# A change to a kernel

A Trainium2 kernel in Tile for eight cores. Each change is traced through the code before it is run; then its result is given, and at the end why.

## The inputs

From the reference program:

~~~python
kernel_name = 'mk_seq_preln_d1_jaxref_r8_f909ba'
_drawn_inputs = setup_float32
def setup_float32(seed: int=0):
    np.random.seed(seed)
    _w = jnp.asarray
    def _L0_attn_setup():
        import jax, jax.numpy as jnp
        import numpy as np
        D_MODEL = 128
        N_HEADS = 16
        D_K = D_MODEL // N_HEADS
        B, S = (4, 256)
        key = jax.random.key(0)
        ks = jax.random.split(key, 9)
        sc = 1.0 / np.sqrt(D_MODEL)
        return {'x': jax.random.normal(ks[0], (B, S, D_MODEL), dtype=jnp.float32), 'Wq': jax.random.normal(ks[1], (D_MODEL, D_MODEL), dtype=jnp.float32) * sc, 'bq': jax.random.normal(ks[2], (D_MODEL,), dtype=jnp.float32) * 0.02, 'Wk': jax.random.normal(ks[3], (D_MODEL, D_MODEL), dtype=jnp.float32) * sc, 'bk': jax.random.normal(ks[4], (D_MODEL,), dtype=jnp.float32) * 0.02, 'Wv': jax.random.normal(ks[5], (D_MODEL, D_MODEL), dtype=jnp.float32) * sc, 'bv': jax.random.normal(ks[6], (D_MODEL,), dtype=jnp.float32) * 0.02, 'Wo': jax.random.normal(ks[7], (D_MODEL, D_MODEL), dtype=jnp.float32) * sc, 'bo': jax.random.normal(ks[8], (D_MODEL,), dtype=jnp.float32) * 0.02}
    _L0_attn_in = _L0_attn_setup()
    def _L0_ffn_setup():
        import jax, jax.numpy as jnp
        import numpy as np
        B, S, D, F, E = (8, 128, 128, 512, 8)
        EPS = 1e-05
        key = jax.random.key(0)
        ks = jax.random.split(key, 4)
        s = 0.02
        return {'input_features': jax.random.normal(ks[0], (B, S, D), jnp.float32), 'centroids': jax.random.normal(ks[1], (E, D), jnp.float32) * 0.1, 'ln_g': jnp.ones((E, D), jnp.float32), 'ln_b': jnp.zeros((E, D), jnp.float32), 'w1': jax.random.normal(ks[2], (E, D, F), jnp.float32) * s, 'b1': jnp.zeros((E, F), jnp.float32), 'w2': jax.random.normal(ks[3], (E, F, D), jnp.float32) * s, 'b2': jnp.zeros((E, D), jnp.float32)}
    _L0_ffn_in = _L0_ffn_setup()
    _d = {'L0_attn_x': _L0_attn_in['x'], 'L0_attn_Wq': _L0_attn_in['Wq'], 'L0_attn_bq': _L0_attn_in['bq'], 'L0_attn_Wk': _L0_attn_in['Wk'], 'L0_attn_bk': _L0_attn_in['bk'], 'L0_attn_Wv': _L0_attn_in['Wv'], 'L0_attn_bv': _L0_attn_in['bv'], 'L0_attn_Wo': _L0_attn_in['Wo'], 'L0_attn_bo': _L0_attn_in['bo'], 'L0_ffn_centroids': _L0_ffn_in['centroids'], 'L0_ffn_ln_g': _L0_ffn_in['ln_g'], 'L0_ffn_ln_b': _L0_ffn_in['ln_b'], 'L0_ffn_w1': _L0_ffn_in['w1'], 'L0_ffn_b1': _L0_ffn_in['b1'], 'L0_ffn_w2': _L0_ffn_in['w2'], 'L0_ffn_b2': _L0_ffn_in['b2']}
    _x0 = _d['L0_attn_x']
    _d['L0_attn_x'] = jax.random.normal(jax.random.fold_in(jax.random.key(0), 1), (4, 1024, 128), dtype=_x0.dtype)
    del _x0
    return _d
def setup_float32(seed=0):
    import zlib
    import numpy as np
    out = dict(_drawn_inputs(seed))
    spreads = {'L0_ffn_ln_g': (1.0, 0.6),
     'L0_ffn_ln_b': (0.0, 2.0),
     'L0_ffn_b1': (0.0, 0.638),
     'L0_ffn_b2': (0.0, 0.1)}
    factors = {'L0_attn_bq': 21.886, 'L0_attn_bk': 64.0}
    for name, (base, spread) in spreads.items():
        noise = np.random.default_rng([zlib.crc32(name.encode()), seed]).standard_normal(out[name].shape)
        drawn = base * np.exp(spread * noise) if base else spread * noise
        out[name] = jnp.asarray(drawn.astype(out[name].dtype))
    for name, factor in factors.items():
        out[name] = (out[name] * factor).astype(out[name].dtype)
    return out
def setup_inputs():
    return {k: jnp.asarray(v).astype(jnp.bfloat16) for k, v in setup_float32(0).items()}
~~~

## The kernel

This version passes the check below. Lines that stand in the diff are not repeated here, as marked.

~~~python
import math
from concourse import mybir
import concourse.bass as bass
from concourse.masks import make_identity
F32 = mybir.dt.float32
BF = mybir.dt.bfloat16
AF = mybir.ActivationFunctionType
# ... lines 8 to 14 stand in the diff
def kernel(tc, ins, outs):
    nc = tc.nc
    out = outs[0]
# ... lines 18 to 134 stand in the diff
            evac_bias(QT[:, g, :], ps[:], bcol[:, g:g + 1], eng)
        def proj_k(g, hf, pool, tag, eng):
# ... lines 137 to 153 stand in the diff
            ss = [scp.tile([128, 2, 512], F32, tag="s", name="s") for _ in range(2)]
            for u in range(4):
                for j in range(4):
                    kt = hf * 4 + u
                    nc.tensor.matmul(
                        ss[j // 2][:, j % 2, u * 128:(u + 1) * 128],
                        KT[32 * j:32 * j + 32, g, kt * 128:(kt + 1) * 128],
                        QT[32 * j:32 * j + 32, g, t * 128:(t + 1) * 128],
                        start=True, stop=True,
                    )
            ps = []
            for s in ss:
                p = pp.tile([128, 2, 512], BF, tag="p", name="p")
                nc.scalar.activation(p[:], s[:], AF.Exp, scale=sc_scale)
                ps.append(p)
            return ps
        cur = {}
        obs = {}
        def pv(r, ps):
            t, g, hf = r // 8, (r // 2) % 4, r % 2
            if hf == 0:
                cur["o"] = pvp.tile([128, 128], F32, tag="o", name="o")
            o = cur["o"]
            for u in range(4):
                for j in range(4):
                    nc.tensor.matmul(
                        o[32 * j:32 * j + 32, :], vaug[:, hf * 4 + u, 4 * g + j, :],
                        ps[j // 2][:, j % 2, u * 128:(u + 1) * 128],
                        start=(hf == 0 and u == 0), stop=(hf == 1 and u == 3),
                    )
            if hf == 1:
                ot = wk.tile([128, 4, 32], F32, tag="ot", name="ot")
                nc.vector.transpose(ot[:].rearrange("p a d -> p (a d)"), o[:])
                rc = wk.tile([128, 4], F32, tag="rc", name="rc")
                nc.vector.reciprocal(rc[:], ot[:, :, 8])
                on = wk.tile([128, 4, 32], BF, tag="on", name="on")
                nc.vector.tensor_tensor(on[:], ot[:], rc[:].unsqueeze(2).to_broadcast([128, 4, 32]), op=OP.mult)
                ob = wk.tile([128, 128], BF, tag=f"ob{g}", name="ob")
                nc.vector.transpose(ob[:], on[:].rearrange("p a d -> p (a d)"))
                obs[(t, g)] = ob
        def setup_slices():
# ... lines 195 to 224 stand in the diff
                nc.vector.tensor_tensor(x1[:], ps[:], xt[:, t, :], op=OP.add)
                s6 = wk.tile([128, 6], F32, tag="s6", name="s6")
                nc.vector.bn_stats(s6[:], x1[:])
                m2 = wk.tile([128, 2], F32, tag="m2", name="m2")
                nc.vector.bn_aggr(m2[:], s6[:])
# ... lines 230 to 268 stand in the diff
                i8 = wk.tile([128, 8], mybir.dt.uint32, tag="i8", name="i8")
# ... lines 270 to 357 stand in the diff
~~~

## The check

Each version is built for the chip and then run in the instruction-level simulator with its race detector on. The run must end, and the outputs must be finite and agree with the reference within bounds. A version can fail by a data race, a semaphore race, a deadlock, NaN or inf, wrong values, a read of memory that it has not written, or a refusal by the build. The simulator fills memory that was never written with NaN and refuses most reads of bytes that still belong to an earlier tile. Tile gives a tile its slot at its first write; tiles of one tag take their slots in the order in which the code first writes them, while other ready work may be reordered; a deadlock over slots is found when the kernel is built.

## Change 1, to the kernel above

~~~diff
--- before.py
+++ after.py
@@ -8,7 +8,6 @@
 OP = mybir.AluOpType
 ET = mybir.EngineType
 EPS = 1e-5
-BIG = 1e30
 NE = 8
 def input_shard_spec():
     return {"L0_attn_x": (("core_a", "core_b"), None, None)}
@@ -18,117 +17,121 @@
     x_in = ins["L0_attn_x"]
     with (
         tc.sbuf_pool(name="cst", bufs=1) as cst,
-        tc.sbuf_pool(name="pp", bufs=6) as pp,
+        tc.sbuf_pool(name="pp", bufs=8) as pp,
         tc.sbuf_pool(name="wk", bufs=2) as wk,
         tc.psum_pool(name="sc", bufs=3) as scp,
         tc.psum_pool(name="pv", bufs=1) as pvp,
         tc.psum_pool(name="ms", bufs=1) as msp,
     ):
-        nc.scalar.preload_act_table_set("natural_log_exp_and_others")
         pid = nc.sync.partition_id()
         half = pid % 2
         xt = cst.tile([128, 8, 128], BF, name="xt")
-        nc.sync.dma_start(out=xt[:, 0:4, :], in_=x_in[0, bass.ds(half * 512, 512), :].rearrange("(p t) d -> p t d", t=4))
-        nc.sync.dma_start(out=xt[:, 4:8, :], in_=x_in[0, bass.ds(512 - half * 512, 512), :].rearrange("(p t) d -> p t d", t=4))
-        wraw = {}
-        for n in ("Wq", "Wk", "Wv"):
-            wraw[n] = cst.tile([128, 128], BF, name="raw" + n)
-            nc.scalar.dma_start(out=wraw[n][:], in_=ins["L0_attn_" + n][:, :])
+        wraw = {n: cst.tile([128, 128], BF, name="raw" + n) for n in ("Wq", "Wk", "Wv")}
         brow = cst.tile([1, 2, 16, 32], BF, name="brow")
         nc.vector.memset(brow[:], 0.0)
         nc.vector.memset(brow[:, 1, :, 8:9], 1.0)
+        for n in ("Wk", "Wq"):
+            nc.scalar.dma_start(out=wraw[n][:], in_=ins["L0_attn_" + n][:, :])
+        nc.scalar.dma_start(out=brow[:, 1, :, 0:8], in_=ins["L0_attn_bk"][:].rearrange("(o h d) -> o h d", o=1, d=8))
         nc.scalar.dma_start(out=brow[:, 0, :, 0:8], in_=ins["L0_attn_bq"][:].rearrange("(o h d) -> o h d", o=1, d=8))
-        nc.scalar.dma_start(out=brow[:, 1, :, 0:8], in_=ins["L0_attn_bk"][:].rearrange("(o h d) -> o h d", o=1, d=8))
+        nc.scalar.dma_start(out=wraw["Wv"][:], in_=ins["L0_attn_Wv"][:, :])
         bvb = cst.tile([128, 16, 8], BF, name="bvb")
         nc.scalar.dma_start(out=bvb[:].rearrange("p h d -> p (h d)"), in_=ins["L0_attn_bv"][:].partition_broadcast(128))
+        nc.sync.dma_start(out=xt[:, 0:4, :], in_=x_in[0, bass.ds(half * 512, 512), :].rearrange("(p t) d -> p t d", t=4))
+        nc.sync.dma_start(out=xt[:, 4:8, :], in_=x_in[0, bass.ds(512 - half * 512, 512), :].rearrange("(p t) d -> p t d", t=4))
+        nc.scalar.preload_act_table_set("natural_log_exp_and_others")
+        wqp = cst.tile([128, 16, 32], BF, name="wqp")
+        wkp = cst.tile([128, 16, 32], BF, name="wkp")
+        nc.vector.memset(wkp[:].bitcast(F32), 0.0)
+        nc.vector.memset(wqp[:].bitcast(F32), 0.0)
+        epst = cst.tile([128, 1], F32, name="epst")
+        nc.vector.memset(epst[:], EPS)
+        mhalf = cst.tile([128, 4], F32, name="mhalf")
+        nc.gpsimd.memset(mhalf[:], -0.5)
+        one1 = cst.tile([1, 1], BF, name="one1")
+        nc.vector.memset(one1[:], 1.0)
         ident = cst.tile([128, 128], BF, name="ident")
         make_identity(nc, ident[:])
-        identf = cst.tile([128, 128], F32, name="identf")
-        nc.gpsimd.tensor_copy(identf[:], ident[:])
-        one1 = cst.tile([1, 1], BF, name="one1")
-        nc.vector.memset(one1[:], 1.0)
-        epst = cst.tile([128, 1], F32, name="epst")
-        nc.vector.memset(epst[:], EPS)
-        wqp = cst.tile([128, 16, 32], BF, name="wqp")
-        wkp = cst.tile([128, 16, 32], BF, name="wkp")
-        nc.vector.memset(wqp[:].bitcast(F32), 0.0)
-        nc.vector.memset(wkp[:].bitcast(F32), 0.0)
-        nc.vector.tensor_copy(wqp[:, :, 0:8], wraw["Wq"][:].rearrange("p (h d) -> p h d", d=8))
-        nc.vector.tensor_copy(wkp[:, :, 0:8], wraw["Wk"][:].rearrange("p (h d) -> p h d", d=8))
         vaug = cst.tile([128, 8, 16, 32], BF, name="vaug")
         nc.gpsimd.memset(vaug[:], 1.0)
         wop = cst.tile([128, 4, 128], BF, name="wop")
         nc.gpsimd.memset(wop[:], 0.0)
+        gbc = cst.tile([128, 128], BF, name="gbc")
+        nc.gpsimd.memset(gbc[:], 0.0)
+        nc.sync.dma_start(out=gbc[0:8, :], in_=ins["L0_ffn_ln_g"][:, :])
+        nc.sync.dma_start(out=gbc[32:40, :], in_=ins["L0_ffn_ln_b"][:, :])
+        nc.sync.dma_start(out=gbc[64:72, :], in_=ins["L0_ffn_centroids"][:, :])
+        b1r = cst.tile([8, 512], BF, name="b1r")
+        nc.sync.dma_start(out=b1r[:], in_=ins["L0_ffn_b1"][:, :])
+        w1 = cst.tile([128, NE, 512], BF, name="w1")
+        w2 = cst.tile([128, 4, NE, 128], BF, name="w2")
+        for e in range(0, NE, 2):
+            nc.sync.dma_start(out=w1[:, e:e + 2, :], in_=ins["L0_ffn_w1"][e:e + 2, :, :].rearrange("e d f -> d e f"))
         for j in range(4):
             nc.sync.dma_start(
                 out=wop[32 * j:32 * j + 8, :, :],
                 in_=ins["L0_attn_Wo"][:, :].rearrange("(g j d) m -> j d g m", g=4, j=4)[j],
             )
         nc.sync.dma_start(out=wop[8:9, 0, :], in_=ins["L0_attn_bo"][:].rearrange("(o m) -> o m", o=1))
-        w1 = cst.tile([128, NE, 512], BF, name="w1")
-        w2 = cst.tile([128, NE, 4, 128], BF, name="w2")
-        nc.sync.dma_start(out=w1[:], in_=ins["L0_ffn_w1"][:, :, :].rearrange("e d f -> d e f"))
-        nc.sync.dma_start(out=w2[:], in_=ins["L0_ffn_w2"][:, :, :].rearrange("e (t f) m -> f e t m", t=4))
-        gbc = cst.tile([128, 128], BF, name="gbc")
-        nc.gpsimd.memset(gbc[:], 0.0)
-        nc.sync.dma_start(out=gbc[0:8, :], in_=ins["L0_ffn_ln_g"][:, :])
-        nc.sync.dma_start(out=gbc[32:40, :], in_=ins["L0_ffn_ln_b"][:, :])
-        nc.sync.dma_start(out=gbc[64:72, :], in_=ins["L0_ffn_centroids"][:, :])
-        b1r = cst.tile([9, 512], BF, name="b1r")
-        nc.gpsimd.memset(b1r[:], 1.0)
-        nc.sync.dma_start(out=b1r[0:8, :], in_=ins["L0_ffn_b1"][:, :])
-        b2p = cst.tile([128, 128], BF, name="b2p")
-        nc.gpsimd.memset(b2p[:], 0.0)
-        nc.sync.dma_start(out=b2p[0:8, :], in_=ins["L0_ffn_b2"][:, :])
+        b2bc = cst.tile([128, NE, 128], BF, name="b2bc")
+        nc.sync.dma_start(out=b2bc[:].rearrange("p e m -> p (e m)"), in_=ins["L0_ffn_b2"][:, :].rearrange("e m -> (e m)").partition_broadcast(128))
+        for f in range(4):
+            nc.sync.dma_start(out=w2[:, f], in_=ins["L0_ffn_w2"][:, f * 128:(f + 1) * 128, :].rearrange("e f m -> f e m"))
         iota8 = cst.tile([128, 8], F32, name="iota8")
         nc.gpsimd.iota(iota8[:], pattern=[[1, 8]], base=0, channel_multiplier=0, allow_small_or_imprecise_dtypes=True)
-        sel9 = cst.tile([9, 8, 8], BF, name="sel9")
-        nc.gpsimd.memset(sel9[:], 1.0)
-        nc.gpsimd.affine_select(out=sel9[:], in_=sel9[:], compare_op=OP.is_equal, fill=0.0, base=0, pattern=[[1, 8], [-1, 8]], channel_multiplier=0)
-        sel8 = cst.tile([8, 8, 8], BF, name="sel8")
-        nc.gpsimd.affine_select(out=sel8[:], in_=sel9[0:8], compare_op=OP.is_equal, fill=0.0, base=0, pattern=[[-1, 8], [0, 8]], channel_multiplier=1)
-        selb = cst.tile([1, 8, 8], BF, name="selb")
-        nc.vector.tensor_scalar(selb[:], sel9[0:1], BIG, -BIG, op0=OP.mult, op1=OP.add)
-        ones1 = cst.tile([1, 512], BF, name="ones1")
-        nc.vector.memset(ones1[:], 1.0)
-        b1all = cst.tile([128, NE, 512], BF, name="b1all")
-        nc.gpsimd.memset(b1all[:], 0.0)
+        identf = cst.tile([128, 128], F32, name="identf")
+        nc.gpsimd.tensor_copy(identf[:], ident[:])
+        ident3 = cst.tile([128, 128], BF, name="ident3")
+        lastr = cst.tile([128, 1], F32, name="lastr")
+        nc.gpsimd.tensor_copy(lastr[:], ident[:, 127:128])
+        nc.gpsimd.tensor_scalar(ident3[:], ident[:], lastr[:], None, op0=OP.subtract)
+        nc.gpsimd.memset(ident3[:, 127:128], 0.0)
+        selc = cst.tile([8, 8, 128], BF, name="selc")
+        nc.gpsimd.memset(selc[:], 0.0)
+        nc.gpsimd.tensor_copy(selc[:, :, 127:128].rearrange("k e o -> k (e o)"), ident[0:8, 0:8])
+        mln = cst.tile([128, NE, 128], BF, name="mln")
         w1p = cst.tile([128, NE, 512], BF, name="w1p")
-        gT = cst.tile([128, 8], F32, name="gT")
-        bT = cst.tile([128, 8, 8], BF, name="bT")
-        nc.gpsimd.memset(bT[:], 0.0)
-        cT = cst.tile([128, 8], F32, name="cT")
-        ohp = [cst.tile([128, 128], BF, name=f"ohp{t}") for t in range(4)]
-        for t in range(4):
-            nc.gpsimd.memset(ohp[t][:], 0.0)
+        gT = cst.tile([128, 72], F32, name="gT")
         xT = cst.tile([128, 1024], BF, name="xT")
         QT = cst.tile([128, 4, 512], BF, name="QT")
         KT = cst.tile([128, 4, 1024], BF, name="KT")
         bcol = cst.tile([128, 8], F32, name="bcol")
+        xnb = [cst.tile([128, 128], BF, name=f"xnb{i}") for i in range(2)]
+        for i in range(2):
+            nc.gpsimd.memset(xnb[i][:, 127:128], 1.0)
         st = cst.tile([128, 8, 6], F32, name="st")
         mv = cst.tile([128, 8, 2], F32, name="mv")
-        lnv = cst.tile([128, 8], F32, name="lnv")
         rstd = cst.tile([128, 8], F32, name="rstd")
         xh = cst.tile([128, 8, 128], BF, name="xh")
-        bp = msp.tile([128, 8], F32, tag="m", name="bp")
-        for i in range(8):
-            nc.tensor.matmul(bp[:, i:i + 1], brow[:].rearrange("o a h d -> o (a h d)")[:, i * 128:(i + 1) * 128], one1[:], start=(i == 0), stop=True, skip_group_check=True)
-        nc.vector.tensor_copy(bcol[:], bp[:])
+        def prep_w(dst, n):
+            nc.vector.tensor_copy(dst[:, :, 0:8], wraw[n][:].rearrange("p (h d) -> p h d", d=8))
         def ln_half(hf):
             sl = slice(hf * 4, hf * 4 + 4)
             for t in range(hf * 4, hf * 4 + 4):
                 nc.vector.bn_stats(st[:, t, :], xt[:, t, :])
                 nc.vector.bn_aggr(mv[:, t, :], st[:, t, :])
-            nc.scalar.activation(lnv[:, sl], mv[:, sl, 1], AF.Ln, bias=epst[:])
-            nc.scalar.activation(rstd[:, sl], lnv[:, sl], AF.Exp, scale=-0.5)
+            if hf == 0:
+                nc.scalar.activation(rstd[:, sl], mv[:, sl, 1], AF.Ln, bias=epst[:])
+                nc.scalar.activation(rstd[:, sl], rstd[:, sl], AF.Exp, scale=-0.5)
+            else:
+                nc.gpsimd.tensor_scalar(rstd[:, sl], mv[:, sl, 1], EPS, None, op0=OP.add)
+                nc.gpsimd.tensor_tensor(rstd[:, sl], rstd[:, sl], mhalf[:], op=OP.pow)
             for t in range(hf * 4, hf * 4 + 4):
                 nc.vector.tensor_scalar(xh[:, t, :], xt[:, t, :], mv[:, t, 0:1], rstd[:, t:t + 1], op0=OP.subtract, op1=OP.mult)
-            tp = scp.tile([128, 512], BF, tag="s", name="tp")
+            if hf == 0:
+                tp = scp.tile([128, 512], BF, tag="s", name="tp")
+            else:
+                tp = msp.tile([128, 512], BF, tag="m", name="tp")
             for i in range(4):
                 nc.tensor.transpose(tp[:, i * 128:(i + 1) * 128], xh[:, hf * 4 + i, :], ident[:])
             nc.vector.tensor_copy(xT[:, hf * 512:(hf + 1) * 512], tp[:])
         wqf = wqp[:].rearrange("p h d -> p (h d)")
         wkf = wkp[:].rearrange("p h d -> p (h d)")
+        def evac_bias(dst, src, b, eng):
+            if eng == "act":
+                nc.scalar.activation(dst, src, AF.Identity, bias=b)
+            else:
+                nc.vector.tensor_scalar(dst, src, b, None, op0=OP.add)
         def proj_q(g, pool, tag, eng):
             ps = pool.tile([128, 512], F32, tag=tag, name="qps")
             nc.tensor.matmul(ps[:], wqf[:, g * 128:(g + 1) * 128], xT[:, 0:512], start=True, stop=True)
@@ -137,17 +140,13 @@
             ps = pool.tile([128, 512], F32, tag=tag, name="kps")
             nc.tensor.matmul(ps[:], wkf[:, g * 128:(g + 1) * 128], xT[:, hf * 512:(hf + 1) * 512], start=True, stop=True)
             evac_bias(KT[:, g, hf * 512:(hf + 1) * 512], ps[:], bcol[:, 4 + g:5 + g], eng)
-        def evac_bias(dst, src, b, eng):
-            if eng == "act":
-                nc.scalar.activation(dst, src, AF.Identity, bias=b)
-            else:
-                nc.vector.tensor_scalar(dst, src, b, None, op0=OP.add)
         def proj_v(hf, pool, tag):
             ps = pool.tile([128, 4, 16, 8], F32, tag=tag, name="vps")
             for i in range(4):
                 nc.tensor.matmul(ps[:, i].rearrange("p h d -> p (h d)"), xT[:, (hf * 4 + i) * 128:(hf * 4 + i + 1) * 128], wraw["Wv"][:], start=True, stop=True)
-            for i in range(4):
-                nc.vector.tensor_tensor(vaug[:, hf * 4 + i, :, 0:8], ps[:, i], bvb[:], op=OP.add)
+            nc.vector.tensor_tensor(
+                vaug[:, hf * 4:hf * 4 + 4, :, 0:8], ps[:],
+                bvb[:].unsqueeze(1).to_broadcast([128, 4, 16, 8]), op=OP.add)
         sc_scale = 1.0 / math.sqrt(8.0)
         def scores(r):
             t, g, hf = r // 8, (r // 2) % 4, r % 2
@@ -195,30 +194,30 @@
             def s_gbc():
                 ps = msp.tile([128, 128], BF, tag="m", name="gps")
                 nc.tensor.transpose(ps[:], gbc[:], ident[:])
-                nc.vector.tensor_copy(gT[:], ps[:, 0:8])
-                for e in range(8):
-                    nc.vector.tensor_copy(bT[:, e, e:e + 1], ps[:, 32 + e:33 + e])
-                nc.vector.tensor_copy(cT[:], ps[:, 64:72])
-                for e in range(8):
-                    nc.gpsimd.tensor_scalar(w1p[:, e, :], w1[:, e, :], gT[:, e:e + 1], 1.0, op0=OP.mult, op1=OP.mult)
+                nc.vector.tensor_copy(gT[:], ps[:, 0:72])
+                for e in range(NE):
+                    nc.gpsimd.tensor_scalar(mln[:, e, :], ident3[:], gT[:, e:e + 1], None, op0=OP.mult)
+                nc.gpsimd.tensor_copy(mln[:, :, 127:128].rearrange("p e o -> p (e o)"), gT[:, 32:40])
             yield s_gbc
-            for e in range(8):
-                def s_b1(e=e):
-                    ps = msp.tile([8, 512], F32, tag="m", name="b1ps")
-                    nc.tensor.matmul(ps[:], bT[:, e, :], w1[:, e, :], start=True, stop=False)
-                    nc.tensor.matmul(ps[:], sel8[:, e, :], b1r[0:8, :], start=False, stop=False)
-                    nc.tensor.matmul(ps[:], selb[:, e, :], ones1[:], start=False, stop=True)
-                    nc.vector.tensor_copy(b1all[0:8, e, :], ps[:])
-                yield s_b1
+            for e in range(NE):
+                def s_w(e=e):
+                    ps = msp.tile([128, 512], F32, tag="m", name="w1ps")
+                    nc.tensor.matmul(ps[:], mln[:, e, :], w1[:, e, :], start=True, stop=False)
+                    nc.tensor.matmul(ps[:], selc[:, e, :], b1r[:], start=False, stop=True)
+                    nc.vector.tensor_copy(w1p[:, e, :], ps[:])
+                yield s_w
         every = [cst.tile([128, 8, 128], BF, name=f"every{t}") for t in range(4)]
         mine = [cst.tile([128, 128], BF, name=f"mine{t}") for t in range(4)]
-        def post_slices(t, cc, tail):
-            d = {}
-            def h_pool():
-                return (scp, "s") if tail else (msp, "m")
-            def s_out():
-                pool, tag = h_pool()
-                ps = pool.tile([128, 128], F32, tag=tag, name="ops")
+        class Post:
+            def __init__(self, t, cc, tail=False):
+                self.t, self.cc, self.tail = t, cc, tail
+            def ps(self, shape, dt, name):
+                if self.tail:
+                    return scp.tile(shape, dt, tag="s", name=name)
+                return msp.tile(shape, dt, tag="m", name=name)
+            def outp(self):
+                t = self.t
+                ps = self.ps([128, 128], F32, "ops")
                 for g in range(4):
                     nc.tensor.matmul(ps[:], obs[(t, g)][:], wop[:, g, :], start=(g == 0), stop=(g == 3))
                 x1 = wk.tile([128, 128], F32, tag="x1", name="x1")
@@ -230,39 +229,33 @@
                 ve = wk.tile([128, 2], F32, tag="ve", name="ve")
                 nc.vector.tensor_scalar(ve[:, 0:1], m2[:, 1:2], EPS, None, op0=OP.add)
                 nc.vector.tensor_scalar(ve[:, 1:2], m2[:, 1:2], 1.0 + EPS, EPS * EPS, op0=OP.mult, op1=OP.add)
-                lv = wk.tile([128, 2], F32, tag="lv", name="lv")
-                nc.scalar.activation(lv[:], ve[:], AF.Ln)
                 r2 = wk.tile([128, 2], F32, tag="r2", name="r2")
-                nc.scalar.activation(r2[:], lv[:], AF.Exp, scale=-0.5)
+                if self.tail:
+                    lv = wk.tile([128, 2], F32, tag="lv", name="lv")
+                    nc.scalar.activation(lv[:], ve[:], AF.Ln)
+                    nc.scalar.activation(r2[:], lv[:], AF.Exp, scale=-0.5)
+                else:
+                    nc.gpsimd.tensor_tensor(r2[:], ve[:], mhalf[:, 0:2], op=OP.pow)
                 xn = wk.tile([128, 128], F32, tag="xn", name="xn")
                 nc.vector.tensor_scalar(xn[:], x1[:], m2[:, 0:1], r2[:, 1:2], op0=OP.subtract, op1=OP.mult)
-                xf = wk.tile([128, 128], F32, tag="xf", name="xf")
-                nc.gpsimd.tensor_scalar(xf[:], x1[:], m2[:, 0:1], r2[:, 0:1], op0=OP.subtract, op1=OP.mult)
+                xb = xnb[t % 2]
+                nc.gpsimd.tensor_copy(xb[:, 0:127], xn[:, 0:127])
+                rho = wk.tile([128, 1], F32, tag="rho", name="rho")
+                nc.vector.scalar_tensor_tensor(rho[:], ve[:, 1:2], r2[:, 0:1], r2[:, 1:2], op0=OP.mult, op1=OP.mult)
                 xs = wk.tile([128, 128], F32, tag="xs", name="xs")
-                nc.gpsimd.tensor_add(xs[:], xf[:], x1[:])
-                dl = wk.tile([128, 1], F32, tag="dl", name="dl")
-                nc.vector.tensor_tensor(dl[:], lv[:, 1:2], lv[:, 0:1], op=OP.subtract)
-                rho = wk.tile([128, 1], F32, tag="rho", name="rho")
-                nc.scalar.activation(rho[:], dl[:], AF.Exp, scale=0.5)
-                d.update(xn=xn, xs=xs, rho=rho)
-            yield s_out
-            def s_tr():
-                pool, tag = h_pool()
-                ps = pool.tile([128, 128], F32, tag=tag, name="xnps")
-                nc.tensor.transpose(ps[:], d["xn"][:], identf[:])
+                nc.gpsimd.tensor_scalar(xs[:], x1[:], m2[:, 0:1], r2[:, 0:1], op0=OP.subtract, op1=OP.mult)
+                nc.gpsimd.tensor_add(xs[:], xs[:], x1[:])
+                self.xn, self.xs, self.rho, self.xb = xn, xs, rho, xb
+            def tr(self):
+                ps = self.ps([128, 128], F32, "xnps")
+                nc.tensor.transpose(ps[:], self.xn[:], identf[:])
                 xnf = wk.tile([128, 128], F32, tag="xnf", name="xnf")
                 nc.vector.tensor_copy(xnf[:], ps[:])
-                xnb = wk.tile([128, 128], BF, tag="xnb", name="xnb")
-                if tail:
-                    nc.scalar.copy(xnb[:], ps[:])
-                else:
-                    nc.vector.tensor_copy(xnb[:], ps[:])
-                d.update(xnf=xnf, xnb=xnb)
-            yield s_tr
-            def s_route():
-                pool, tag = h_pool()
-                ps = pool.tile([128, 8], F32, tag=tag, name="afps")
-                nc.tensor.matmul(ps[:], d["xnf"][:], cT[:], start=True, stop=True)
+                self.xnf = xnf
+            def route(self):
+                t = self.t
+                ps = self.ps([128, 8], F32, "afps")
+                nc.tensor.matmul(ps[:], self.xnf[:], gT[:, 64:72], start=True, stop=True)
                 af = wk.tile([128, 8], F32, tag="af", name="af")
                 nc.vector.tensor_copy(af[:], ps[:])
                 m8 = wk.tile([128, 8], F32, tag="m8", name="m8")
@@ -270,88 +263,130 @@
                 nc.vector.max_with_indices(out_max=m8[:], out_indices=i8[:], in_=af[:])
                 i0 = wk.tile([128, 1], F32, tag="i0", name="i0")
                 nc.vector.tensor_copy(i0[:], i8[:, 0:1])
-                nc.vector.tensor_scalar(ohp[t][:, 0:8], iota8[:], i0[:], None, op0=OP.is_equal)
+                oh = wk.tile([128, 8], F32, tag="oh", name="oh")
+                nc.vector.tensor_scalar(oh[:], iota8[:], i0[:], None, op0=OP.is_equal)
+                if not self.tail:
+                    dm = wk.tile([128, NE, 128], BF, tag="dm", name="dm")
+                    for e in range(NE):
+                        nc.gpsimd.tensor_scalar(dm[:, e, :], ident[:], oh[:, e:e + 1], None, op0=OP.mult)
+                    self.dm = dm
                 z = wk.tile([128, 1], F32, tag="z", name="z")
-                nc.vector.tensor_scalar(z[:], m8[:, 0:1], d["rho"][:], -80.0, op0=OP.mult, op1=OP.max)
+                nc.vector.tensor_scalar(z[:], m8[:, 0:1], self.rho[:], -80.0, op0=OP.mult, op1=OP.max)
                 ez = wk.tile([128, 1], F32, tag="ez", name="ez")
                 nc.scalar.activation(ez[:], z[:], AF.Exp, scale=-1.0)
-                al = wk.tile([128, 1], F32, tag="al", name="al")
                 nc.vector.tensor_scalar(ez[:], ez[:], 1.0, None, op0=OP.add)
-                nc.vector.reciprocal(al[:], ez[:])
-                d.update(al=al)
-            yield s_route
-            def s_oht():
-                pool, tag = h_pool()
-                ps = pool.tile([128, 128], BF, tag=tag, name="ohps")
-                nc.tensor.transpose(ps[:], ohp[t][:], ident[:])
-                oht = wk.tile([128, 128], BF, tag="oht", name="oht")
-                nc.vector.tensor_copy(oht[:], ps[:])
-                ht = wk.tile([128, NE, 4, 128], BF, tag="ht", name="ht")
-                d.update(oht=oht, ht=ht)
-            yield s_oht
-            for e in range(NE):
-                def s_h(e=e):
-                    pool, tag = h_pool()
-                    ps = pool.tile([128, 4, 128], F32, tag=tag, name="hps")
+                nc.vector.reciprocal(ez[:], ez[:])
+                am = wk.tile([128, 8], F32, tag="am", name="am")
+                nc.vector.tensor_scalar(am[:], oh[:], ez[:], None, op0=OP.mult)
+                self.am = am
+                bt = wk.tile([128, NE, 128], F32, tag="bt", name="bt")
+                nc.gpsimd.tensor_tensor(bt[:], b2bc[:], am[:].unsqueeze(2).to_broadcast([128, NE, 128]), op=OP.mult)
+                nc.gpsimd.tensor_add(bt[:, 0:4, :], bt[:, 0:4, :], bt[:, 4:8, :])
+                nc.gpsimd.tensor_add(bt[:, 0:2, :], bt[:, 0:2, :], bt[:, 2:4, :])
+                nc.gpsimd.tensor_add(bt[:, 0, :], bt[:, 0, :], bt[:, 1, :])
+                nc.gpsimd.tensor_add(self.xs[:], self.xs[:], bt[:, 0, :])
+            def xm(self, q):
+                if q == 0:
+                    self.xmt = wk.tile([128, NE, 128], BF, tag="xm", name="xm")
+                    self.ht = wk.tile([128, 4, 128], BF, tag="ht", name="ht")
+                ps = self.ps([128, 4, 128], F32, "xmps")
+                nc.tensor.matmul(ps[:], self.xb[:], self.dm[:, 4 * q:4 * q + 4, :], start=True, stop=True)
+                nc.vector.tensor_copy(self.xmt[:, 4 * q:4 * q + 4, :], ps[:])
+            def h(self, f):
+                ps = self.ps([128, 128], F32, "hps")
+                for e in range(NE):
+                    nc.tensor.matmul(ps[:], w1p[:, e, f * 128:(f + 1) * 128], self.xmt[:, e, :], start=(e == 0), stop=(e == NE - 1))
+                nc.vector.tensor_scalar(self.ht[:, f, :], ps[:], 0.0, None, op0=OP.max)
+            def y(self, q):
+                ps = self.ps([128, 2, 128], F32, "yps")
+                for f in range(4):
+                    nc.tensor.matmul(ps[:], self.ht[:, f, :], w2[:, f, 2 * q:2 * q + 2, :], start=(f == 0), stop=(f == 3))
+                self.comb(ps, 2 * q)
+            def comb(self, ps, e0):
+                for i in range(2):
+                    e = e0 + i
+                    dst = mine[self.t] if e == NE - 1 else self.xs
+                    nc.vector.scalar_tensor_tensor(dst[:], ps[:, i, :], self.am[:, e:e + 1], self.xs[:], op0=OP.mult, op1=OP.add)
+                if e0 == NE - 2:
+                    self.cc.remote_dma_broadcast_einops(every[self.t][:], mine[self.t][:], remote_sem=self.cc.sems[self.t], repeat="R p f -> S p R f")
+            def dense(self):
+                ps = self.ps([128, 128], BF, "xtps")
+                nc.tensor.transpose(ps[:], self.xb[:], ident[:])
+                xbt = wk.tile([128, 128], BF, tag="xbt", name="xbt")
+                nc.scalar.copy(xbt[:], ps[:])
+                hts = []
+                for e in range(NE):
+                    ps = self.ps([128, 4, 128], F32, "hps")
                     for f in range(4):
-                        nc.tensor.matmul(ps[:, f, :], w1p[:, e, f * 128:(f + 1) * 128], d["xnb"][:], start=True, stop=False)
-                        nc.tensor.matmul(ps[:, f, :], b1all[:, e, f * 128:(f + 1) * 128], d["oht"][:], start=False, stop=True)
-                    if tail and e % 2 == 1:
-                        nc.scalar.activation(d["ht"][:, e], ps[:], AF.Relu)
+                        nc.tensor.matmul(ps[:, f, :], w1p[:, e, f * 128:(f + 1) * 128], xbt[:], start=True, stop=True)
+                    ht = wk.tile([128, 4, 128], BF, tag=f"hd{e}", name="hd")
+                    if e % 2 == 0:
+                        nc.scalar.activation(ht[:], ps[:], AF.Relu)
                     else:
-                        nc.vector.tensor_scalar(d["ht"][:, e], ps[:], 0.0, None, op0=OP.max)
-                yield s_h
-            for q in range(4):
-                def s_y(q=q):
-                    if q == 0:
-                        pool, tag = h_pool()
-                        d["y"] = pool.tile([128, 128], F32, tag=tag, name="yps")
-                        nc.tensor.matmul(d["y"][:], d["oht"][:], b2p[:], start=True, stop=False)
-                    for e in (2 * q, 2 * q + 1):
+                        nc.vector.tensor_scalar(ht[:], ps[:], 0.0, None, op0=OP.max)
+                    hts.append(ht)
+                for q in range(4):
+                    ps = self.ps([128, 2, 128], F32, "yps")
+                    for i in range(2):
+                        e = 2 * q + i
                         for f in range(4):
-                            nc.tensor.matmul(d["y"][:], d["ht"][:, e, f, :], w2[:, e, f, :], start=False, stop=(e == 7 and f == 3))
-                    if q == 3:
-                        nc.vector.scalar_tensor_tensor(mine[t][:], d["y"][:], d["al"][:], d["xs"][:], op0=OP.mult, op1=OP.add)
-                        cc.remote_dma_broadcast_einops(every[t][:], mine[t][:], remote_sem=cc.sems[t], repeat="R p f -> S p R f")
-                yield s_y
-        oview = out[:, :, :].rearrange("b (h p t) d -> p b h t d", h=2, t=4)
+                            nc.tensor.matmul(ps[:, i, :], hts[e][:, f, :], w2[:, f, e, :], start=(f == 0), stop=(f == 3))
+                    self.comb(ps, 2 * q)
+        oview = out[:, :, :].rearrange("b (h p t) d -> p (b h) t d", h=2, t=4)
+        def emit_out(t, cc):
+            cc.wait_inc(cc.sems[t], 16, acquire=[every[t][:]])
+            nc.sync.dma_start(out=oview[:, 0:4, t, :], in_=every[t][:, 0:4, :])
+            nc.sync.dma_start(out=oview[:, 4:8, t, :], in_=every[t][:, 4:8, :])
+        prep_w(wkp, "Wk")
+        prep_w(wqp, "Wq")
+        bp = msp.tile([128, 8], F32, tag="m", name="bp")
+        for i in range(8):
+            nc.tensor.matmul(bp[:, i:i + 1], brow[:].rearrange("o a h d -> o (a h d)")[:, i * 128:(i + 1) * 128], one1[:], start=(i == 0), stop=True, skip_group_check=True)
+        nc.vector.tensor_copy(bcol[:], bp[:])
         ln_half(0)
         proj_k(0, 0, scp, "s", "dve")
         proj_q(0, scp, "s", "act")
         with tc.collective(replica_groups=[list(range(8))], shared_outs=[e[:] for e in every], sems=4) as cc:
-            queue = []
-            def more(it):
-                queue.extend(list(it))
-            def run_one():
-                if queue:
-                    queue.pop(0)()
             with tc.manual_schedule(engines={ET.PE}):
-                prev = scores(0)
-                ln_half(1)
-                proj_k(0, 1, msp, "m", "dve")
-                proj_v(0, msp, "m")
-                proj_v(1, msp, "m")
-                for g in range(1, 4):
-                    queue.append(lambda g=g: proj_q(g, msp, "m", "dve"))
-                    queue.append(lambda g=g: proj_k(g, 0, msp, "m", "dve"))
-                    queue.append(lambda g=g: proj_k(g, 1, msp, "m", "dve"))
-                more(setup_slices())
-                for r in range(1, 33):
-                    nxt = scores(r) if r < 32 else None
-                    run_one()
-                    pv(r - 1, prev)
-                    if r % 8 == 0 and r < 32:
-                        more(post_slices(r // 8 - 1, cc, False))
-                    run_one()
-                    if len(queue) > 2 * (8 - (r % 8)):
-                        run_one()
-                    prev = nxt
-                while queue:
-                    run_one()
-                for s in post_slices(3, cc, True):
-                    s()
+                todo = {r: [] for r in range(0, 40)}
+                def at(r, *fns):
+                    todo[r].extend(fns)
+                at(0, lambda: ln_half(1), lambda: proj_k(0, 1, msp, "m", "dve"), lambda: proj_v(0, msp, "m"))
+                at(1, lambda: proj_k(1, 0, msp, "m", "dve"), lambda: proj_q(1, msp, "m", "dve"))
+                at(2, lambda: proj_v(1, msp, "m"), lambda: proj_k(1, 1, msp, "m", "dve"))
+                at(3, lambda: proj_k(2, 0, msp, "m", "dve"), lambda: proj_q(2, msp, "m", "dve"))
+                at(4, lambda: proj_k(2, 1, msp, "m", "dve"), lambda: proj_k(3, 0, msp, "m", "dve"))
+                at(5, lambda: proj_q(3, msp, "m", "dve"), lambda: proj_k(3, 1, msp, "m", "dve"))
+                sl = list(setup_slices())
+                at(6, sl[0])
+                for e in range(NE):
+                    at(7 + e, sl[1 + e])
+                posts = [Post(t, cc) for t in range(3)] + [Post(3, cc, True)]
+                base = [10, 18, 26]
+                for t in range(3):
+                    P, b = posts[t], base[t]
+                    if t < 2:
+                        plan = [(0, P.outp), (1, P.tr), (2, P.route), (4, lambda P=P: P.xm(0)), (5, lambda P=P: P.xm(1))]
+                        plan += [(6 + f, lambda P=P, f=f: P.h(f)) for f in range(4)]
+                        plan += [(10 + q, lambda P=P, q=q: P.y(q)) for q in range(4)]
+                    else:
+                        plan = [(0, P.outp), (1, P.tr), (1, P.route), (3, lambda P=P: P.xm(0)), (3, lambda P=P: P.xm(1))]
+                        plan += [(4 + f // 2, lambda P=P, f=f: P.h(f)) for f in range(4)]
+                        plan += [(6 + q // 2, lambda P=P, q=q: P.y(q)) for q in range(4)]
+                    for k, fn in plan:
+                        at(b + k, fn)
+                pst = {}
+                for r in range(0, 34):
+                    if r < 32:
+                        pst[r] = scores(r)
+                    if r >= 2:
+                        pv(r - 2, pst.pop(r - 2))
+                    for fn in todo[r]:
+                        fn()
+                P = posts[3]
+                P.outp()
+                P.tr()
+                P.route()
+                P.dense()
             for t in range(4):
-                cc.wait_inc(cc.sems[t], 16, acquire=[every[t][:]])
-                for b in range(4):
-                    for h in range(2):
-                        nc.sync.dma_start(out=oview[:, b, h, t, :], in_=every[t][:, 2 * b + h, :])
+                emit_out(t, cc)
~~~

### Trace

1. Hunks in order.
- `BIG` goes.
- `pp` goes from 6 to 8 slots.
- Constants are reordered. New: `mhalf`, `ident3`, `lastr`, `selc`, `mln`, `b2bc`, `xnb[0..1]`. `gT` grows to 72 columns, `b1r` has 8 rows, `w2` is `[128, 4, NE, 128]`. `sel9`, `sel8`, `selb`, `ones1`, `b1all`, `bT`, `cT`, `ohp`, `b2p`, `lnv` go.
- `ln_half(1)` uses Pool `pow` and the "m" tag.
- `proj_v` evacuates in one instruction.
- Setup builds `w1p` by matmul.
- `post_slices` becomes class `Post`.
- The loop becomes a fixed `todo` plan with `pv` two rounds behind, and output DMAs merge four slices.

2. Removed names. Lines 195 to 224 and 230 to 268 and 270 to 357 all stand in the diff, so every use of `sel9`, `cT`, `ohp`, `b1all`, `BIG` can be looked for. `s_gbc`, `s_b1`, `s_oht`, `s_h` and `s_y` held them and are replaced. `h_pool` becomes `self.ps`. `evac_bias` moves above its callers. No dangling name is found.

3. PSUM. `scp` has 3 slots of `[128, 2, 512]` F32, two banks each: 6. `pvp` 1, `msp` 1: 8 banks. Among the "m" tiles: `tp` 1 KiB, `vps` 4*16*8*4 = 2048 bytes, `w1ps`, `xmps`, `hps` at most 2048 bytes, `yps` 1 KiB. Each fits one bank. SBUF comes to roughly 140 KiB, far below the 208 KiB limit.

4. Does every `scores(r)` find its projections? Order inside a trip is scores, pv, todo. Before the loop: K(0,0), Q(0).
- r=1 needs K(0,1), issued in todo[0].
- r=2 needs K(1,0), Q(1): todo[1].
- r=3 needs K(1,1): todo[2].
- r=4: K(2,0), Q(2) in todo[3]. r=5: K(2,1) in todo[4].
- r=6: K(3,0) in todo[4], Q(3) in todo[5]. r=7: K(3,1) in todo[5].
- `pv(0)` at r=2 needs V half 0 from todo[0]; `pv(1)` at r=3 needs half 1 from todo[2].
All are written earlier in program order.

5. Can the lag deadlock `pp`? At r, live p tiles belong to r, r-1, r-2: six of eight slots, and `pv(r-2)` releases two before the next scores. Each pair of "s" tiles is freed by `AF.Exp`, which waits only on free `pp` slots. At r=31, `pv(29)` follows; r=32 and 33 run `pv(30)`, `pv(31)`. No cycle.

6. Is `obs` ready? `P.outp` of t=0 stands at r=10; `obs[(0, 3)]` is made by `pv(7)` at r=9. t=1: r=18, `pv(15)` at 17. t=2: r=26, `pv(23)` at 25. t=3 after the loop, `pv(31)` at 33. With `bufs=2`, the third `ob0` comes at r=19 (`pv(17)`), and the first was read at r=10.

7. The `wk` tags across posts. Post 0 lives r=10..23, post 1 r=18..31, post 2 r=26..33, post 3 after. No three overlap, so two slots of `xs`, `am`, `xm`, `ht` suffice. `xnb[0]` is shared by t=0 and t=2: the last read for t=0 is `xm(1)` at r=15, the rewrite is at r=26. Column 127 is memset to 1.0 and the copies touch only `[:, 0:127]`, so it stays 1.0.

8. Does the folded weight still compute the same layer? `ident3[d, m]` is `ident[d, m]` minus 1 on row 127, with column 127 zero. `mln[d, e, m]` is g[d] times that. `w1ps[m]` is then g_m w1[m] - g_127 w1[127] for m<127. Since `xn` has zero mean over features, x_127 = -sum of the others, so the product over 127 rows equals the full one. Column 127 of `mln` is overwritten with `gT[:, 32:40]`, the LN bias, giving row 127 = sum b[d] w1[d]. The second matmul adds `selc[k, e, 127]` = `ident[k, e]` times `b1r`: b1[e]. The constant 1.0 in `xb` picks it up. The bf16 rounding of 127 features and of the differences is somewhat larger than before, but the residual in `xs` is F32 and routing still uses F32 `xnf`.

9. `gT[:, 0:72]` reads 72 transposed columns of `gbc`; the whole tile is memset before its three DMAs, so columns 8..31 and 40..63 are zeros, not unwritten bytes. Scales sit at 0:8, biases at 32:40, centroids at 64:72, as used.

10. Expert masking. `xm`: lhsT `xb` [tokens, features], rhs `dm[:, 4q:4q+4, :]` diagonal by `oh`; result [features, 4, tokens], zero for tokens of other experts, row 127 included. Summing e=0..7 in `h` yields the routed expert's hidden vector. `y` gives [tokens, 2, 128] with `w2[:, f, 2q:2q+2, :]`; that layout matches the DMA `"e f m -> f e m"` for f. `comb` weights by `am[:, e]`, zero elsewhere. For q=3, e=6 writes `xs`, e=7 reads it and writes `mine`. `bt` folds 8 to 4 to 2 to 1, adding am*b2.

11. The tail: `dense` has no `dm`, and `route` skips it there; `dense` reads `xbt`, with row 127 of ones, for each expert and masks only in `comb`. In `yps`, the i=0 group ends at f=3 before i=1 starts. The Trainium skill's PSUM page says a group's first matmul clears written bits of the bank, not data; with nothing left to accumulate in i=0, its sums stand.

12. Numbers of `rho`: ve1 * ve0^-0.5 * ve1^-0.5 = sqrt(ve1/ve0), equal to the old exp(0.5*(ln ve1 - ln ve0)). Both are positive, so `pow` gives no NaN. `mhalf[:, 0:2]` and `mhalf[:]` match `ve` and `rstd[:, sl]` in shape.

13. Operand legality. Pool instructions touch `mv`, `ve`, `ident`, `gT`, `oh`, `b2bc`, `am`, `bt`: all SBUF, as the skill's PSUM page requires for Pool. `comb` has one PSUM tensor input. `proj_v` has three free dimensions. Whether the build takes `OP.pow` in a Pool `tensor_tensor`, the Trainium skill does not say; a slight risk of a refusal remains.

14. Collective: one broadcast per t into `every[t]` on `sems[t]`, waited once at 16 in `emit_out`, as printed before. `(b h)` merges because h steps 512 rows and b 1024, so index 2b+h keeps its place. `mine[t]` is written once per t.

15. Weighing: no unordered access, unwritten read or slot cycle is found. The riskiest new access is the full-width read of `xb`, closed by `nc.gpsimd.memset(xnb[i][:, 127:128], 1.0)` with the copy limited to 0:127. What remains is Pool `pow` acceptance and the extra rounding of the folded weights. The forecast is a pass.

Verdict before the run: it passes the check (chance of passing: 82 in 100).

### Result

The version passed the check.

## Why change 1 passed

A near version was refused by the build:

~~~text
AssertionError: tensor_scalar on nc.gpsimd: op0=add and op1=pow must each be one of bypass, add, subtract, mult, max, min, is_equal, is_gt, is_ge, is_le, is_lt, the Pool engine's TENSOR_SCALAR op set (neuron-cc: NCC_IXCG966 "Instruction engine check failed (Pool)"; a bit-vector op pair is a Vector-engine-only form there, NCC_IBIR766). not_equal and the bit-vector ops run on nc.vector.tensor_scalar; divide, pow, mod and abs_max on neither engine's tensor_scalar
~~~

From that version to this one:

~~~diff
--- before.py
+++ after.py
@@ -47,4 +47,6 @@
         epst = cst.tile([128, 1], F32, name="epst")
         nc.vector.memset(epst[:], EPS)
+        mhalf = cst.tile([128, 4], F32, name="mhalf")
+        nc.gpsimd.memset(mhalf[:], -0.5)
         one1 = cst.tile([1, 1], BF, name="one1")
         nc.vector.memset(one1[:], 1.0)
@@ -113,5 +115,6 @@
                 nc.scalar.activation(rstd[:, sl], rstd[:, sl], AF.Exp, scale=-0.5)
             else:
-                nc.gpsimd.tensor_scalar(rstd[:, sl], mv[:, sl, 1], EPS, -0.5, op0=OP.add, op1=OP.pow)
+                nc.gpsimd.tensor_scalar(rstd[:, sl], mv[:, sl, 1], EPS, None, op0=OP.add)
+                nc.gpsimd.tensor_tensor(rstd[:, sl], rstd[:, sl], mhalf[:], op=OP.pow)
             for t in range(hf * 4, hf * 4 + 4):
                 nc.vector.tensor_scalar(xh[:, t, :], xt[:, t, :], mv[:, t, 0:1], rstd[:, t:t + 1], op0=OP.subtract, op1=OP.mult)
@@ -233,5 +236,5 @@
                     nc.scalar.activation(r2[:], lv[:], AF.Exp, scale=-0.5)
                 else:
-                    nc.gpsimd.tensor_scalar(r2[:], ve[:], -0.5, None, op0=OP.pow)
+                    nc.gpsimd.tensor_tensor(r2[:], ve[:], mhalf[:, 0:2], op=OP.pow)
                 xn = wk.tile([128, 128], F32, tag="xn", name="xn")
                 nc.vector.tensor_scalar(xn[:], x1[:], m2[:, 0:1], r2[:, 1:2], op0=OP.subtract, op1=OP.mult)
~~~

The place where this version could most easily have broken is the reciprocal square root on Pool. The near version wrote it as a `tensor_scalar` with `pow`: `EPS, -0.5, op0=OP.add, op1=OP.pow` in `ln_half(1)`, and `-0.5, None, op0=OP.pow` for `r2`. The build stopped it. The message names op0=add and op1=pow, which is the `ln_half` line. The `r2` line breaks the same rule, but no message for it is printed.

The deciding rule comes from the message: Pool's `tensor_scalar` takes only the listed ops, and `pow` is on neither engine's `tensor_scalar`.

The passing version keeps only `op0=OP.add` there, an op in the list. It raises to the power with `nc.gpsimd.tensor_tensor(..., op=OP.pow)` against `mhalf`, filled by `nc.gpsimd.memset(mhalf[:], -0.5)`. Shapes agree: `rstd[:, sl]` is 128 by 4, like `mhalf[:]`, and `ve[:]` is 128 by 2, like `mhalf[:, 0:2]`. All operands are in SBUF, as the PSUM page demands of Pool. The message does not speak of `tensor_tensor`; the pass shows that the builder accepts `pow` there. A run on a chip: not run.

The trace in hindsight. The forecast was right. Step 13 met the deciding place but left it open: "Whether the build takes `OP.pow` in a Pool `tensor_tensor`"; the result settles that it does. The pass also settles step 8's doubt about extra rounding: it stays within the bounds. Step 5 is false in "which waits only on free `pp` slots": the activation also reads `s[:]`, so it waits for the score matmuls too; six of eight slots still stands. Step 2 is false in "held them": `sel9` and `BIG` stood only among the constants, `cT` and `ohp` were also used in `s_route`, which it does not list, and `s_gbc` stays in a changed form; that no dangling name is left still stands. Step 15 named the read of `xb` as riskiest, while the near version broke at `pow`. No step rested on left-out lines.

To carry over. When a power or other unusual ALU op moves to Pool, check it against the op set of that very instruction: here `pow` was refused in `tensor_scalar` and accepted in `tensor_tensor` with a constant tile.
